# A change to a kernel

A Trainium2 kernel in raw Bass. Each change is traced through the code before it is run; then its result is given, and at the end why.

## The inputs

The reference program's inputs, by name, type and shape:

~~~text
x: float32 [12500, 64]
src: int32 [412500]
dst: int32 [412500]
edge_attr_4: float32 [412500, 4]
L0_gnn_weight: float32 [64, 64]
L1_gnn_Wm1: float32 [132, 64]
L1_gnn_bm1: float32 [64]
L1_gnn_gm1: float32 [64]
L1_gnn_betm1: float32 [64]
L1_gnn_Wm2: float32 [64, 64]
L1_gnn_bm2: float32 [64]
L1_gnn_gm2: float32 [64]
L1_gnn_betm2: float32 [64]
L1_gnn_Wu1: float32 [128, 64]
L1_gnn_bu1: float32 [64]
L1_gnn_gu1: float32 [64]
L1_gnn_betu1: float32 [64]
L1_gnn_Wu2: float32 [64, 64]
L1_gnn_bu2: float32 [64]
L1_gnn_gu2: float32 [64]
L1_gnn_betu2: float32 [64]
~~~

## The kernel

This version passes the check below. Parts that the changes do not touch are left out, as marked.

~~~python
from contextlib import ExitStack
import numpy as np
import concourse.bass as bass
from concourse import mybir
F32 = mybir.dt.float32
BF16 = mybir.dt.bfloat16
I32 = mybir.dt.int32
U16 = mybir.dt.uint16
ALU = mybir.AluOpType
ACT = mybir.ActivationFunctionType
AX = mybir.AxisListType.X
ds = bass.ds
P = 128
N, D, E = 12500, 64, 412500
NCH = -(-N // P)
NC = NCH + 1
NFAKE = NCH * P
NROW = NC * P
COLS = 3224
# ... lines 20 to 24 left out
REC = 8
# ... lines 26 to 43 left out
def build(nc, x, src, dst, attr, w0t, wm1, bm1, gm1, betm1, wm2, bm2, gm2, betm2,
# ... lines 45 to 57 left out
    with ctx:
# ... lines 59 to 61 left out
        def sem(name):
            s = nc.alloc_semaphore(name)
            phase_sems.append(s)
            return s
# ... lines 66 to 71 left out
        HA = sb("HA", [P, NC * (D + AGW)])
# ... lines 73 to 77 left out
        iota_b = sb("iota_b", [P, P], BF16)
# ... lines 79 to 113 left out
        def consume(eng, s, n=1):
            eng.wait_ge(s, n)
            eng.sem_inc(s, -n)
        def bcast(a, n):
            return a.unsqueeze(2).to_broadcast([a.shape[0], a.shape[1], n])
        s_c, s_p, s_ld, s_ip = sem("c_v"), sem("c_p"), sem("c_ld"), sem("c_ip")
        with nc.Block() as block:
# ... lines 121 to 140 left out
            def _(v):
# ... lines 142 to 144 left out
                v.tensor_copy(iota_b[:, :], iota_i[:, :]).then_inc(s_c, 1)
# ... lines 146 to 155 left out
        def layernorm(v, link, mean, var, tmp):
            link(v.tensor_reduce(mean, X[:, :, :], AX, ALU.add))
            link(v.tensor_scalar(mean, mean, 1.0 / D, None, ALU.mult))
            link(v.tensor_tensor(H3, X[:, :, :], bcast(mean, D), ALU.subtract))
# ... lines 160 to 172 left out
        def artanh_finish(v, link, z, lnp, lnm, sel, t1, t2, o):
            link(v.tensor_tensor(o, lnp, lnm, ALU.subtract))
# ... lines 175 to 181 left out
            link(v.tensor_tensor(t2, t2, o, ALU.subtract))
# ... lines 183 to 194 left out
        s_v, s_a, s_t, s_w, s_st = (sem(f"n0_{k}") for k in "vatws")
# ... lines 196 to 200 left out
        with nc.Block() as block:
# ... lines 202 to 210 left out
            def _(v):
# ... lines 212 to 221 left out
                with v.Fori(0, NIT) as i:
# ... lines 223 to 263 left out
            def _(a):
                a.wait_ge(s_v, 7)
                a.activation(RT, VA, ACT.Sqrt).then_inc(s_a, 1)
                with a.Fori(0, NIT) as i:
# ... lines 268 to 273 left out
                a.activation(LP, RT, ACT.Ln, bias=1.0).then_inc(s_a, 1)
                a.activation(LM, RT, ACT.Ln, bias=1.0, scale=-1.0).then_inc(s_a, 1)
# ... lines 276 to 280 left out
                a.activation(LP, RT, ACT.Ln, bias=1.0).then_inc(s_a, 1)
                a.activation(LM, RT, ACT.Ln, bias=1.0, scale=-1.0).then_inc(s_a, 1)
            @block.tensor
            def _(t):
                t.wait_ge(s_st, 32)
                with t.Fori(0, NIT) as i:
# ... lines 287 to 295 left out
        end_phase()
        top[0] = 0
        d_i = HA[:, 0:COLS].bitcast(I32)
        S = HA[:, COLS:COLS + COLS // 2].bitcast(BF16)
        PC = HA[:, COLS + COLS // 2:3 * COLS].bitcast(BF16).rearrange("p (j c) -> p j c", c=3)
        J = 26
        NS = COLS // J
        L = 8
        NW = 4
        GJ = J // 2
        CH = 15
        DUMP = NBLK * P * TB
        assert COLS == NS * J and NS % 2 == 0
        assert J * P + (L - 1) * NC <= NW * P * L and NW * P * L == 2 * P * TB
        WS = NW * P
        MID = WS * L // 2
        DH = [take(J * WS // 2, BF16) for _ in range(2)]
        s_i = big[:, 0:COLS].bitcast(I32)
        junk = big[:, COLS:2 * COLS]
        lo_i = junk.bitcast(I32)
        junk_b = junk[:, 0:COLS // 2].bitcast(BF16)
        junk_a = junk[:, COLS // 2:COLS].bitcast(BF16)
        EX = [take(J * CH * L // 2, BF16) for _ in range(2)]
        EX4 = [e.rearrange("p (j c l) -> p j c l", c=CH, l=L) for e in EX]
        JNC = J * NC // 2
        B = [HA[:, 3 * COLS + b * JNC:3 * COLS + (b + 1) * JNC].bitcast(BF16) for b in range(2)]
        assert 3 * COLS + 2 * JNC <= NC * (D + AGW)
        B3 = [x.rearrange("p (j c) -> p j c", c=NC) for x in B]
        prod = take(J * NC)
        attb = [take(J * 4) for _ in range(2)]
        rem = take(J * 4)
        PA = [take(J * 12 // 2, BF16).rearrange("p (j q a) -> p j q a", q=3, a=4) for _ in range(2)]
        OHL = [take(J * L // 2, BF16).rearrange("p (j l) -> p j l", l=L) for _ in range(2)]
        same = take(2 * GJ * GJ // 2, BF16)
        same4 = same.rearrange("p (g j k) -> p g j k", g=2, j=GJ)
        earlier_f = take(GJ * GJ)
        earlier = take(GJ * GJ // 2 + 1, BF16)[:, 0:GJ * GJ]
        wp = [take(J) for _ in range(2)]
        sel, seg_f = take(J), [take(J) for _ in range(2)]
        q_i, sg_i, l_i = (take(J, I32) for _ in range(3))
        stage = [take(NW * L * REC) for _ in range(2)]
        stage4 = [z.rearrange("p (w l c) -> p w l c", l=L, c=REC) for z in stage]
        ix = [take(NW, I32) for _ in range(2)]
        ACTD = 12
        apart = [[take(WS // 2, BF16) for _ in range(ACTD)] for _ in range(2)]
        iota_w = take(WS // 2, BF16)
        crow = take(NW * CH * L // 2, BF16)
        crow4 = crow.rearrange("p (w c l) -> p w c l", c=CH, l=L)
        tri_b, ones_b = take(P // 2, BF16), take(P // 2, BF16)
        n_i = take(NC, I32)
        n8, gpos = take(NC), [take(NC) for _ in range(2)]
        INC, ANC, STEP = take(NC + 1), take(NC + 2), take(NC + 1)
        hit = take(NW * (NC + 1))
        hit3 = hit.rearrange("p (w c) -> p w c", w=NW)
        g8, dsum, dest = take(NW), take(NW), [take(NW) for _ in range(2)]
        late = HA[:, 3 * COLS + 2 * JNC:NC * (D + AGW)]
        zeros = late[:, P:P + J * 4]
        CD = 58
        idc_i = late[:, P + J * 4:P + J * 4 + TCOL].bitcast(I32)
        early = [J * WS // 2]
        def take_early(words, dt=F32):
            a = big[:, early[0]:early[0] + words]
            early[0] += words
            assert early[0] <= J * WS
            return a if dt == F32 else a.bitcast(dt)
        over, nthr = take_early(NC), take_early(NC)
        cnt, tiles, incl, zc = [take_early(NC) for _ in range(4)]
        tot_i = take_early(NC, I32)
        tri = take_early(P)
        tgrid_i, tgrid, idc = take_early(TCOL, I32), take_early(TCOL), take_early(TCOL)
        blank = late[:, 0:P]
        assert TB * REC == P
        blank3 = blank.rearrange("p (t w) -> p t w", w=REC)
        RT = [ps[:, b * 512:b * 512 + 384] for b in range(2)]
        Y = [ps[:, 1024 + b * 512:1024 + b * 512 + NW * CH * L] for b in range(2)]
        Y4 = [y.rearrange("p (w c l) -> p w c l", c=CH, l=L) for y in Y]
        A2 = ps[:, 2048:2048 + 2 * NC].rearrange("p (g c) -> p g c", g=2)
        l_f = ps[:, 2560:2560 + J]
        zps = ps[:, 2560 + J:2561 + J].to_broadcast([P, NC])
        s_v, s_cnt, s_cntd, s_tot, s_mm, s_pool, s_ld, s_bl, s_clr, s_blank, s_cnta, s_over = (
            sem(f"so_{k}") for k in ("v", "cnt", "cntd", "tot", "mm", "pool", "ld", "bl", "clr", "blank", "cnta", "over"))
        s_c, s_sq = sem("so_chain"), sem("so_square")
        b_rdy, rt_rdy, l_rdy, pa_rdy, d_rdy, da_rdy, e_rdy, y_rdy, st_rdy, seg_rdy = (
            sem(f"so_{k}") for k in ("b", "rt", "l", "pa", "d", "da", "e", "y", "st", "seg"))
        scat = sem("so_scat")
# ... lines 381 to 387 stand in the diff
            @block.sync
            def _(sp):
                sp.wait_ge(s_v, 2)
                for t_, a_ in ((s_i, src), (d_i, dst)):
                    sp.dma_start(t_[0:P - 1, :], a_[0:(P - 1) * COLS].rearrange("(p j) -> p j", p=P - 1)).then_inc(s_ld, 16)
                    sp.dma_start(t_[P - 1:P, 0:LASTE], a_[(P - 1) * COLS:E].rearrange("(p j) -> p j", p=1)).then_inc(s_ld, 16)
                sp.wait_ge(s_bl, 4)
                sp.dma_start(rec_d.rearrange("(k p t) w -> p k (t w)", p=P, t=TB),
                             blank.unsqueeze(1).to_broadcast([P, NBLK + 2, TB * REC])).then_inc(s_blank, 16)
                sp.dma_start(rec2_blk[NBLK:NBLK + 2].rearrange("k p w -> p k w"),
                             blank.unsqueeze(1).to_broadcast([P, 2, TB * REC])).then_inc(s_blank, 16)
                def rest(b, s):
                    a0 = attr[0:(P - 1) * COLS, :].rearrange("(p j) w -> p (j w)", p=P - 1)
                    sp.dma_start(attb[b][0:P - 1, :], a0[:, ds(s * (J * 4), J * 4)]).then_inc(att_in[b], 16)
                def load(b, s):
                    consume(sp, att_free[b])
                    rest(b, s)
                    a1 = attr[(P - 1) * COLS:E, :].rearrange("(a j) w -> a (j w)", a=1)
                    sp.dma_start(attb[b][P - 1:P, :], a1[:, ds(s * (J * 4), J * 4)]).then_inc(att_in[b], 16)
                with sp.Fori(0, FULL // 2) as i:
                    for b in range(2):
                        load(b, i * 2 + b)
                load(0, FULL - 1)
                for s in range(FULL, NS):
                    b, n = s % 2, max(LASTE - s * J, 0)
                    consume(sp, att_free[b])
                    rest(b, s)
                    if n > 0:
                        sp.dma_start(attb[b][P - 1:P, n * 4:J * 4], zeros[0:1, 0:(J - n) * 4]).then_inc(s_z, 16)
                        sp.wait_ge(s_z, 16)
                        e0 = (P - 1) * COLS + s * J
                        sp.dma_start(attb[b][P - 1:P, 0:n * 4], attr[e0:e0 + n, :].rearrange("(a j) w -> a (j w)", a=1)
                                     ).then_inc(att_in[b], 16)
                    else:
                        sp.dma_start(attb[b][P - 1:P, :], zeros[0:1, :]).then_inc(att_in[b], 16)
                    if s == FULL:
                        sp.wait_ge(s_v, 21)
                        sp.dma_start(ids_d.rearrange("(p c) -> p c", p=P), idc_i).then_inc(s_ld, 16)
                        sp.wait_ge(s_ld, 80)
                        sp.dma_start(ids[0:1, :], ids_d.rearrange("(a n) -> a n", a=1)).then_inc(s_ld, 16)
                        sp.wait_ge(s_ld, 96)
            @block.vector
            def _(v):
# ... lines 431 to 443 left out
                link(v.tensor_copy(S, lo_i))
                with v.Fori(0, CD) as c:
                    v.tensor_scalar(junk_b, S, iota_f[:, ds(c, 1)], None, ALU.is_equal, ALU.add,
# ... lines 447 to 450 left out
                v.tensor_tensor(cnt[:, CD:NC], over[:, CD - 1:NC - 1], over[:, CD:NC], ALU.subtract).then_inc(s_clr, 1)
# ... lines 452 to 461 left out
                link(v.tensor_scalar(PC[:, :, 2], lo_i, -1.0, None, ALU.mult))
                for w in range(NW):
                    v.tensor_scalar(iota_w[:, w * P:(w + 1) * P], iota_f[:, :], float(w * P - WS // 2), None, ALU.add)
                    v.tensor_scalar(g8[:, w:w + 1], iota_p[:, 0:1], float(L), float(w * P * L - MID), ALU.mult, ALU.add)
                v.wait_ge(s_pool, 5)
                v.tensor_copy(tri_b, tri)
                v.tensor_copy(ones_b, ones[:, :])
                v.tensor_copy(earlier, earlier_f)
                v.memset(crow, 0.0)
                for z in stage:
                    v.memset(z, 0.0)
                link(v.tensor_copy(tgrid, tgrid_i))
                for c, value in enumerate((-1.0, float(N // P * P), float(N % P))):
                    v.memset(crow4[0:1, :, c, :], value)
                v.memset(ANC[:, 0:1], 0.0)
                v.memset(ps[:, 2560 + J:2561 + J], 0.0)
                v.memset(ANC[:, NC + 1:NC + 2], float(DUMP + MID))
                link(v.memset(INC[:, 0:1], float(-MID)))
                v.wait_ge(s_mm, 1)
                link(v.tensor_scalar(tot_i, ps[:, 0:NC], float(2 * P - 1 + L - 1), None, ALU.add))
                link(v.tensor_scalar(tot_i, tot_i, 8, 1, ALU.logical_shift_right, ALU.logical_shift_left))
                link(v.tensor_copy(tiles, tot_i))
                link(v.tensor_tensor_scan(incl, tiles, zc, 0.0, ALU.add, ALU.add))
                link(v.tensor_tensor(gpos[0], incl, tiles, ALU.subtract))
                link(v.tensor_scalar(gpos[0], gpos[0], float(P), None, ALU.mult))
                for c in range(TCOL):
                    last = v.tensor_scalar(junk[:, c * NC:(c + 1) * NC], incl, tgrid[:, c:c + 1], None,
                                           ALU.is_le, ALU.add, accum_out=idc[:, c:c + 1])
                link(last)
                link(v.tensor_scalar(idc_i, idc, float(NC - 1), None, ALU.min))
                assert k[0] == 21, k
                count = [0]
                def go(ins):
                    count[0] += 1
                    ins.then_inc(s_c, 1)
                    return count[0]
                def need(n):
                    v.wait_ge(s_c, n)
                def settle():
# ... lines 501 to 511 stand in the diff
                                           cols.unsqueeze(2).to_broadcast([P, 2, GJ, GJ]), ALU.is_equal))
                    need(n)
                    m = same.rearrange("p (g m) -> p g m", g=2)
                    n = go(v.tensor_tensor(m, m, earlier.unsqueeze(1).to_broadcast([P, 2, GJ * GJ]), ALU.mult))
                    need(n)
                    go(v.tensor_reduce(wp[b], same.rearrange("p (j k) -> p j k", k=GJ), AX, ALU.add))
                def attributes(b):
                    consume(v, att_in[b], 32)
                    consume(v, pa_free[b])
                    a3 = attb[b].rearrange("p (j a) -> p j a", a=4)
                    r3 = rem.rearrange("p (j a) -> p j a", a=4)
                    need(go(v.tensor_copy(PA[b][:, :, 0, :], a3)))
                    need(go(v.tensor_tensor(r3, a3, PA[b][:, :, 0, :], ALU.subtract)))
                    v.sem_inc(att_free[b], 1)
                    need(go(v.tensor_copy(PA[b][:, :, 1, :], r3)))
                    need(go(v.tensor_tensor(r3, r3, PA[b][:, :, 1, :], ALU.subtract)))
                    need(go(v.tensor_copy(PA[b][:, :, 2, :], r3)))
                    v.sem_inc(pa_rdy, 1)
                def take_out(b):
                    consume(v, y_rdy)
                    v.sem_inc(da_free[b], 1)
                    v.sem_inc(e_free[b], 1)
                    consume(v, st_free[b])
                    go(v.tensor_copy(ix[b], dest[b]))
                    go(v.tensor_copy(stage4[b][:, :, :, 0], Y4[b][:, :, 0, :]))
                    go(v.tensor_reduce(stage4[b][:, :, :, 1], Y4[b][:, :, 1:3, :].rearrange("p w c l -> p w l c"),
                                       AX, ALU.add))
                    n = go(v.tensor_reduce(stage4[b][:, :, :, 2:6],
                                           Y4[b][:, :, 3:CH, :].rearrange("p w (q a) l -> p w l a q", a=4), AX, ALU.add))
                    need(n)
                    v.sem_inc(y_free[b], 1)
                    v.sem_inc(st_rdy, 1)
                def supertile(b, s, first=False, last=False):
                    consume(v, rt_rdy)
                    n_all = RT[b][:, 256:256 + NC]
                    need(go(v.tensor_scalar(n_i, n_all, float(L - 1), None, ALU.add)))
                    need(go(v.tensor_scalar(n_i, n_i, 3, 3, ALU.logical_shift_right, ALU.logical_shift_left)))
                    need(go(v.tensor_copy(n8, n_i)))
                    need(go(v.tensor_tensor_scan(INC[:, 1:NC + 1], n8, zps, float(-MID), ALU.add, ALU.add)))
                    a2 = go(v.tensor_tensor(A2, INC[:, 0:NC].unsqueeze(1).to_broadcast([P, 2, NC]),
                                            RT[b][:, 0:256].rearrange("p (g c) -> p g c", g=2)[:, :, 0:NC], ALU.add))
                    go(v.tensor_tensor(gpos[1 - b], gpos[b], n_all, ALU.add))
                    need(a2)
                    n = go(v.tensor_tensor(prod.rearrange("p (g j c) -> p g j c", g=2, j=GJ),
# ... lines 556 to 561 stand in the diff
                    li = go(v.tensor_scalar(l_i, q_i, L - 1, None, ALU.bitwise_and))
                    need(sg)
                    seg = go(v.tensor_copy(seg_f[b], sg_i))
                    need(li)
                    lf = go(v.tensor_copy(l_f, l_i))
                    need(seg)
                    v.sem_inc(seg_rdy, 1)
                    need(lf)
                    need(go(v.tensor_tensor(OHL[b], iota_b[:, 0:L].unsqueeze(1).to_broadcast([P, J, L]),
                                            l_f.unsqueeze(2).to_broadcast([P, J, L]), ALU.is_equal)))
                    v.sem_inc(l_rdy, 1)
                    for j in range(J - ACTD):
                        n = go(v.tensor_scalar(DH[b][:, j * WS:(j + 1) * WS], iota_w, seg_f[b][:, j:j + 1], None, ALU.is_equal))
                    if not first:
                        take_out(1 - b)
# ... lines 577 to 583 stand in the diff
                    go(v.tensor_tensor(STEP, ANC[:, 1:NC + 2], ANC[:, 0:NC + 1], ALU.subtract))
                    need(go(v.tensor_tensor(hit3, INC.unsqueeze(1).to_broadcast([P, NW, NC + 1]),
                                            g8.unsqueeze(2).to_broadcast([P, NW, NC + 1]), ALU.is_le)))
                    need(go(v.tensor_tensor(hit3, hit3, STEP.unsqueeze(1).to_broadcast([P, NW, NC + 1]), ALU.mult)))
                    need(go(v.tensor_reduce(dsum, hit3, AX, ALU.add)))
                    go(v.tensor_tensor(dest[b], dsum, g8, ALU.add))
# ... lines 590 to 596 stand in the diff
                supertile(1, 1)
                with v.Fori(1, NS // 2 - 1) as i:
                    for b in range(2):
                        supertile(b, i * 2 + b)
                supertile(0, NS - 2)
                supertile(1, NS - 1, last=True)
                take_out(1)
                settle()
            @block.tensor
            def _(t):
                t.wait_ge(s_cntd, 1)
                t.matmul(ps[:, 0:NC], ones[:, :], cnt, start=True, stop=True).then_inc(s_mm, 1)
                for b in range(2):
                    for z in (da_free, e_free, y_free):
                        t.sem_inc(z[b], 1)
                def ranks(b):
                    consume(t, b_rdy)
                    for j in range(GJ):
                        t.matmul(RT[b][:, 0:NC], tri_b, B3[b][:, j, :], start=(j == 0), stop=(j == GJ - 1))
                    for j in range(GJ, J):
                        t.matmul(RT[b][:, 128:128 + NC], tri_b, B3[b][:, j, :], start=(j == GJ), stop=False)
                    for j in range(GJ):
                        t.matmul(RT[b][:, 128:128 + NC], ones_b, B3[b][:, j, :], start=False, stop=(j == GJ - 1))
                    for j in range(J):
                        m = t.matmul(RT[b][:, 256:256 + NC], ones_b, B3[b][:, j, :], start=(j == 0), stop=(j == J - 1))
                    m.then_inc(rt_rdy, 1)
                def place(b):
                    consume(t, y_free[b])
                    consume(t, e_rdy)
                    consume(t, d_rdy)
                    consume(t, da_rdy)
                    for w in range(NW):
                        o = Y[b][:, w * CH * L:(w + 1) * CH * L]
                        t.matmul(o, ones_b, crow[:, w * CH * L:(w + 1) * CH * L], start=True, stop=False)
                        for j in range(J):
                            m = t.matmul(o, DH[b][:, j * WS + w * P:j * WS + (w + 1) * P],
# ... lines 633 to 643 stand in the diff
            def _(a):
                a.wait_ge(s_clr, 3)
                a.wait_ge(s_v, 4)
                with a.Fori(0, NC - CD) as c:
                    a.activation(junk_a, S, ACT.Sign, bias=nthr[:, ds(c + (CD - 1), 1)],
                                 accum_out=over[:, ds(c + (CD - 1), 1)]).then_inc(s_cnta, 1)
                    a.wait_ge(s_cnta, 1)
                    a.sem_inc(s_cnta, -1)
                a.sem_inc(s_over, 1)
                def segments(b):
                    consume(a, seg_rdy)
                    consume(a, da_free[b])
                    for n in range(ACTD):
                        j = J - ACTD + n
                        a.activation(apart[b][n], iota_w, ACT.Square, scale=-1.0, bias=seg_f[b][:, j:j + 1]).then_inc(s_sq, 1)
                    for n in range(ACTD):
                        j = J - ACTD + n
                        a.wait_ge(s_sq, n + 1)
                        last = a.activation(DH[b][:, j * WS:(j + 1) * WS], apart[b][n], ACT.Relu, scale=-1.0, bias=1.0)
                    last.then_inc(da_rdy, 1)
                    a.sem_inc(s_sq, -ACTD)
                with a.Fori(0, NS // 2) as i:
                    for b in range(2):
                        segments(b)
            @block.gpsimd
            def _(gp):
                gp.memset(tri, 0.0).then_inc(s_pool, 1)
                gp.memset(earlier_f, 1.0).then_inc(s_pool, 1)
                gp.wait_ge(s_pool, 2)
                gp.affine_select(out=tri, in_=tri, compare_op=ALU.is_ge, fill=1.0,
                                 base=0, pattern=[[-1, P]], channel_multiplier=1).then_inc(s_pool, 1)
                e3 = earlier_f.rearrange("p (j k) -> p j k", k=GJ)
                gp.affine_select(out=e3, in_=e3, compare_op=ALU.is_gt, fill=0.0,
                                 base=0, pattern=[[1, GJ], [-1, GJ]], channel_multiplier=0).then_inc(s_pool, 1)
                gp.iota(tgrid_i, [[2, TCOL]], base=0, channel_multiplier=2 * TCOL).then_inc(s_pool, 1)
                for b in range(2):
                    gp.sem_inc(pa_free[b], 1)
                    gp.sem_inc(st_free[b], 1)
                gp.wait_ge(s_blank, 32)
                def spread(b, s):
                    consume(gp, l_rdy)
                    consume(gp, pa_rdy)
                    consume(gp, e_free[b])
                    gp.tensor_tensor(EX4[b][:, :, 0:3, :], PC[:, ds(s * J, J), :].unsqueeze(3).to_broadcast([P, J, 3, L]),
                                     OHL[b].unsqueeze(2).to_broadcast([P, J, 3, L]), ALU.mult).then_inc(e_done, 1)
                    gp.tensor_tensor(EX4[b][:, :, 3:CH, :],
                                     PA[b].rearrange("p j q a -> p j (q a)").unsqueeze(3).to_broadcast([P, J, 12, L]),
                                     OHL[b].unsqueeze(2).to_broadcast([P, J, 12, L]), ALU.mult).then_inc(e_done, 1)
                    consume(gp, e_done, 2)
                    gp.sem_inc(e_rdy, 1)
                    gp.sem_inc(pa_free[b], 1)
                def scatter(b, s):
                    consume(gp, st_rdy)
                    if not isinstance(s, int) or s > 0:
                        hold(gp, "p", scat, s * (16 * NW))
                        gp.sem_inc(st_free[1 - b], 1)
# ... lines 700 to 712 stand in the diff
            link(v.tensor_copy(table[:, :, 0, :], src))
            link(v.tensor_tensor(tmp, src, table[:, :, 0, :], ALU.subtract))
            link(v.tensor_copy(table[:, :, 1, :], tmp))
            link(v.tensor_tensor(tmp, tmp, table[:, :, 1, :], ALU.subtract))
            link(v.tensor_copy(table[:, :, 2, :], tmp))
        OTP = ps[:, 0:1024].bitcast(BF16)
        XS = ps[:, 1024:2048].rearrange("p (t d) -> p t d", d=D)
        XSF = ps[:, 1024:2048]
        X2 = ps[:, 2048:2048 + 3 * TB]
        RECT = ps[:, 2560:2560 + P]
        E1P = ps[:, 3072:4096]
        class Pass:
            def __init__(self, name, row):
                self.row = row
                self.G = [take(TB * row) for _ in range(2)]
                self.rec = [take(TB * REC) for _ in range(2)]
                self.idx = [take(TB, I32) for _ in range(2)]
                self.O = [take(TB * P // 2, BF16) for _ in range(2)]
                self.OT = take(TB * P // 2, BF16)
                two = lambda k: [sem(f"{name}_{k}{b}") for b in range(2)]
                self.rec_in, self.idx_rdy, self.gath, self.g_free, self.stored, self.oh, self.ot_used = (
                    two(k) for k in ("rec", "idx", "gath", "gfree", "stored", "onehot", "oused"))
                self.ot_done, self.ot_cp, self.xs_done, self.xs_free = (
                    sem(f"{name}_{k}") for k in ("otdone", "otcp", "xsdone", "xsfree"))
        def load_records(sp, q, extra=()):
            for b in range(2):
                sp.dma_start(q.rec[b], rec2_blk[b]).then_inc(q.rec_in[b], 16)
            with sp.Fori(0, NBLK // 2) as i:
                for b in range(2):
                    hold(sp, "s", q.oh[b], i + 1)
                    hold(sp, "s", q.idx_rdy[b], i + 1)
                    for e in extra:
                        hold(sp, "s", e[b], i + 1)
                    sp.dma_start(q.rec[b], rec2_blk[ds(i * 2 + (2 + b), 1), :, :].rearrange("k p w -> p (k w)")
                                 ).then_inc(q.rec_in[b], 16)
            for b in range(2):
                sp.wait_ge(q.rec_in[b], 16 * (NBLK // 2 + 1))
        def indices(a, q, b, i):
            hold(a, "a", q.rec_in[b], i * 16 + 16)
            a.activation(q.idx[b], q.rec[b].rearrange("p (t w) -> p t w", w=REC)[:, :, 1], ACT.Copy
                         ).then_inc(q.idx_rdy[b], 1)
        def gathers(gp, q, table):
            with gp.Fori(0, NBLK // 2) as i:
# ... lines 756 to 763 left out
        def onehots(v, q, b, i):
            hold(v, "v", q.rec_in[b], i * 16 + 16)
            hold(v, "v", q.ot_used[b], i + 1)
            for t in range(TB):
                last = v.tensor_scalar(q.O[b][:, t * P:(t + 1) * P], iota_b[:, :], q.rec[b][:, t * REC:t * REC + 1],
                                       None, ALU.is_equal)
# ... lines 770 to 809 left out
        q2t = take(NC).unsqueeze(2)
        s_v, s_in = sem("t0_v"), sem("t0_in")
# ... lines 812 to 842 left out
        two = lambda k: [sem(f"l0_{k}{b}") for b in range(2)]
        idx_rdy, sb_in, sb_free = (two(k) for k in ("idx", "sb", "sbfree"))
        rec_in, rec_free, slot_rdy, gath, g_rdy, g_free, stored = (
            [sem(f"l0_{k}{g}") for g in range(4)] for k in ("rec", "recfree", "slot", "gath", "grdy", "gfree", "stored"))
        xs_rdy, xs_free = two("xs"), two("xsfree")
# ... lines 848 to 859 left out
        def each_block(eng, body, part=None):
            for q in range(4):
                with eng.Fori(PARTS[q], PARTS[q + 1]) as i:
# ... lines 863 to 889 left out
        with nc.Block() as block:
            @block.sync
            def _(sp):
# ... lines 893 to 896 left out
                def spread(g, i, k, last=False, end=False):
                    b = g % 2
                    consume(sp, slot_rdy[g])
                    sp.dma_start(slots_d[ds(k, 1), :].rearrange("k (p t) -> p (k t)", p=P), slot[g]).then_inc(slot_st, 16)
                    sp.dma_start(rec2_blk[ds(k, 1), :, :].rearrange("k p w -> p (k w)"), rec[g]).then_inc(kept[g], 16)
                    consume(sp, slot_st, 16)
                    consume(sp, sb_free[b])
                    sp.dma_start(SB[b], slots_d[ds(k, 1), :].to_broadcast([P, TB * P])).then_inc(sb_in[b], 16)
                    if not end:
                        consume(sp, rec_free[g])
                        consume(sp, kept[g], 16)
                        sp.dma_start(rec3[g], rec_tile[ds(k + 4, 1), :, :, :].rearrange("k p t w -> p (k t) w")
                                     ).then_inc(rec_in[g], 16)
                each_block(sp, spread)
# ... lines 911 to 929 left out
            def _(a):
# ... lines 931 to 942 left out
                def part_functions(q):
# ... lines 944 to 947 left out
                    a.activation(W1[:, 0:n], R2[:, c], ACT.Ln, bias=1.0).then_inc(s_logs, 1)
                    a.activation(W2[:, 0:n], R2[:, c], ACT.Ln, bias=1.0, scale=-1.0).then_inc(s_logs, 1)
# ... lines 950 to 968 left out
            def _(v):
                def onehot(b):
                    consume(v, sb_in[b], 16)
                    v.tensor_scalar(OT[b], SB[b], iota_p[:, 0:1], None, ALU.is_equal).then_inc(s_oh, 1)
# ... lines 973 to 994 left out
                def part_weights(q):
# ... lines 996 to 1005 left out
                    link(v.tensor_tensor(w1, w1, w2, ALU.subtract))
# ... lines 1007 to 1019 left out
        s_v, s_a, s_t = sem("w_v"), sem("w_a"), sem("w_t")
        with nc.Block() as block:
# ... lines 1022 to 1042 left out
            def _(a):
                a.activation(W2, R2, ACT.Square, accum_out=ssq).then_inc(s_a, 1)
# ... lines 1045 to 1047 left out
                a.activation(lp, ssq, ACT.Ln, bias=1.0).then_inc(s_a, 1)
                a.activation(lm, ssq, ACT.Ln, bias=1.0, scale=-1.0).then_inc(s_a, 1)
                a.wait_ge(s_v, 27)
                a.activation(R2, R2, ACT.Exp, scale=-1.0).then_inc(s_a, 1)
# ... lines 1052 to 1055 left out
        class Sums:
            def __init__(self, name, width):
# ... lines 1058 to 1061 left out
                two = lambda k: [sem(f"{name}_{k}{b}") for b in range(2)]
                self.inn, self.oh, self.mm, self.freed = (two(k) for k in ("in", "oh", "mm", "free"))
# ... lines 1064 to 1093 left out
        def each_block(eng, body):
            with eng.Fori(0, NBLK // 4) as i:
# ... lines 1096 to 1099 left out
        def weighted_onehots(eng, who, g, i, tiles):
            hold(eng, who, in4[g], i * 32 + 32)
            hold(eng, who, w_in[g], i * 2 + 1)
            for n in tiles:
                last = eng.tensor_scalar(O4[g][:, n * P:(n + 1) * P], iota_f[:, :],
                                         rec4[g][:, n * REC:n * REC + 1], wl[g][:, n:n + 1], ALU.is_equal, ALU.mult)
            last.then_inc(oh4[g], 1)
        with nc.Block() as block:
# ... lines 1108 to 1111 left out
            def _(a):
                def weights(g, i):
                    hold(a, "a", u0.mm[g % 2], i * 4 + (2 + g // 2 * 2))
                    a.activation(wl[g], R2[:, ds(i * (4 * TB) + g * TB, TB)], ACT.Copy).then_inc(w_in[g], 1)
                    a.activation(wneg[g], R2[:, ds(i * (4 * TB) + g * TB, TB)], ACT.Copy, scale=-1.0).then_inc(w_in[g], 1)
                    hold(a, "a", in4[g], i * 32 + 32)
                    hold(a, "a", w_in[g], i * 2 + 2)
                    for n in range(POOL0, ACT0):
                        a.activation(apart[n - POOL0], iota_f[:, :], ACT.Square, scale=-1.0,
                                     bias=rec4[g][:, n * REC:n * REC + 1]).then_inc(s_apart, 1)
                    for n in range(POOL0, ACT0):
                        a.wait_ge(s_apart, n - POOL0 + 1)
                        last = a.activation(O4[g][:, n * P:(n + 1) * P], apart[n - POOL0], ACT.Relu,
                                            scale=wneg[g][:, n:n + 1], bias=wl[g][:, n:n + 1])
# ... lines 1126 to 1129 left out
            def _(sp):
# ... lines 1131 to 1138 left out
                with sp.Fori(1, NBLK // 4) as i:
# ... lines 1140 to 1144 left out
            def _(v):
# ... lines 1146 to 1154 left out
                with v.Fori(0, NBLK // 4) as i:
# ... lines 1156 to 1181 left out
        s_v, s_a = sem("m_v"), sem("m_a")
# ... lines 1183 to 1235 left out
        with nc.Block() as block:
            @block.sync
            def _(sp):
# ... lines 1239 to 1243 left out
                sp.dma_start(bm1b, bm1.rearrange("(a n) -> a n", a=1).to_broadcast([P, D])).then_inc(s_wd, 16)
# ... lines 1245 to 1249 left out
            def _(v):
# ... lines 1251 to 1254 left out
                with v.Fori(0, NIT) as i:
# ... lines 1256 to 1260 left out
                    link(v.tensor_tensor(SA3, PAB[:, :, 0:D], bm1b.unsqueeze(1).to_broadcast([P, CPI, D]), ALU.add))
# ... lines 1262 to 1266 left out
            def _(a):
                with a.Fori(0, NIT) as i:
# ... lines 1269 to 1271 left out
            def _(t):
                t.wait_ge(s_wd, 80)
                with t.Fori(0, NIT) as i:
# ... lines 1275 to 1307 left out
        two = lambda k: [sem(f"l1_{k}{b}") for b in range(2)]
        four = lambda k: [sem(f"l1_{k}{g}") for g in range(4)]
        idx_rdy, sb_in, sb_free, xs_rdy, xs_free, e_st, bn_free = (
            two(k) for k in ("idx", "sb", "sbfree", "xs", "xsfree", "est", "bnfree"))
# ... lines 1312 to 1315 left out
        def every_block(eng, body):
            for g in range(4):
                body(g, 0, g, g == 0)
            with eng.Fori(1, NBLK // 4) as i:
# ... lines 1320 to 1323 left out
        with nc.Block() as block:
            @block.sync
            def _(sp):
# ... lines 1327 to 1334 left out
                def spread(g, i, k, first=False, last=False, end=False):
                    b = g % 2
                    consume(sp, sb_free[b])
                    sp.dma_start(SB[b], slots_d[ds(k, 1), :].to_broadcast([P, TB * P])).then_inc(sb_in[b], 16)
                    if not end:
                        consume(sp, rec_free[g], 2)
                        sp.dma_start(rec[g], rec2_blk[ds(k + 4, 1), :, :].rearrange("k p w -> p (k w)")
                                     ).then_inc(rec_in[g], 16)
                every_block(sp, spread)
# ... lines 1344 to 1358 left out
            def _(a):
# ... lines 1360 to 1376 left out
                def step(g, i, k, first=False, last=False, end=False):
# ... lines 1378 to 1383 left out
                    if not first:
# ... lines 1385 to 1395 left out
            def _(t):
# ... lines 1397 to 1417 left out
                def step(g, i, k, first=False, last=False, end=False):
                    consume(t, ot_rdy)
                    chunks = chunks_of(t, k * (TB // 2))
                    for q in range(4):
# ... lines 1422 to 1427 left out
                        if q == 1 and not first:
# ... lines 1429 to 1439 left out
            def _(v):
# ... lines 1441 to 1443 left out
                def onehot(b):
                    consume(v, sb_in[b], 16)
                    v.tensor_scalar(OT[b], SB[b], iota_p[:, 0:1], None, ALU.is_equal).then_inc(s_oh, 1)
# ... lines 1447 to 1455 left out
                def step(g, i, k, first=False, last=False, end=False):
# ... lines 1457 to 1477 left out
                    if not first:
# ... lines 1479 to 1485 left out
        def batchnorm_edges(name, gamma, beta, scale, shift, bias=None, pad_of=None):
# ... lines 1487 to 1490 left out
            with nc.Block() as block:
                @block.sync
                def _(sp):
                    n = 0
                    for t_, a_ in ((g, gamma), (be, beta)) + (((bi, bias),) if bias is not None else ()):
                        for h in range(2):
                            sp.dma_start(t_[h * D:(h + 1) * D, :], a_.rearrange("(n a) -> n a", a=1)).then_inc(s_d, 16)
                    sp.wait_ge(s_d, 96 if bias is not None else 64)
# ... lines 1499 to 1505 left out
                def _(a):
                    a.wait_ge(s_v, 15)
                    a.activation(t3, t2, ACT.Sqrt).then_inc(s_a, 1)
                    if pad_of is None:
                        a.wait_ge(s_v, 25)
                        a.activation(zpad[:, :], shift, ACT.Relu).then_inc(s_a, 1)
                @block.vector
                def _(v):
# ... lines 1514 to 1532 left out
                    link(v.tensor_tensor(t2, sums[:, 1:2], t1, ALU.subtract))
                    link(v.tensor_scalar(t2, t2, 0.0, None, ALU.max))
                    link(v.tensor_scalar(t2, t2, EPS, None, ALU.add))
                    v.wait_ge(s_d, 96 if bias is not None else 64)
                    if bias is None:
# ... lines 1538 to 1543 left out
                    link(v.tensor_tensor(scale, g, t2, ALU.mult))
                    link(v.tensor_tensor(t1, sums[:, 0:1], bi, ALU.subtract))
                    link(v.tensor_tensor(t1, t1, scale, ALU.mult))
                    link(v.tensor_tensor(shift, be, t1, ALU.subtract))
# ... lines 1548 to 1559 left out
        with nc.Block() as block:
            @block.sync
            def _(sp):
# ... lines 1563 to 1570 left out
                with sp.Fori(1, NBLK // 4) as i:
# ... lines 1572 to 1576 left out
            def _(a):
                for b in range(2):
                    a.sem_inc(y_mm[b], 1)
                def relu(g, i):
# ... lines 1581 to 1583 left out
                    a.activation(Z[b], E1[g], ACT.Relu, bias=shift1[:, :], scale=scale1[:, :]).then_inc(y_z[b], 1)
                each_block(a, relu)
            @block.tensor
            def _(t):
                t.wait_ge(s_wd, 32)
                with t.Fori(0, NBLK // 2) as i:
# ... lines 1590 to 1597 left out
            def _(v):
# ... lines 1599 to 1601 left out
                with v.Fori(0, NBLK // 2) as i:
# ... lines 1603 to 1610 left out
        batchnorm_edges("bn2", gm2, betm2, scale2[:, :], shift2[:, :], bias=bm2, pad_of=zpad)
# ... lines 1612 to 1620 left out
        s_v, s_t = sem("v_v"), sem("v_t")
# ... lines 1622 to 1641 left out
        def plain_onehots(eng, b, tiles):
            for n in tiles:
                last = eng.tensor_scalar(u1.O[b][:, n * P:(n + 1) * P], iota_f[:, :],
                                         u1.rec[b][:, n * REC:n * REC + 1], None, ALU.is_equal)
            last.then_inc(u1.oh[b], 1)
        with nc.Block() as block:
            @block.gpsimd
            def _(gp):
# ... lines 1650 to 1656 left out
                with gp.Fori(1, NBLK // 2) as i:
# ... lines 1658 to 1660 left out
            def _(sp):
# ... lines 1662 to 1666 left out
                with sp.Fori(0, NBLK // 2 - 1) as i:
# ... lines 1668 to 1672 left out
            def _(a):
                def relu1(b, i):
# ... lines 1675 to 1677 left out
                    a.activation(Z[b], E1[b], ACT.Relu, bias=shift1[:, :], scale=scale1[:, :]).then_inc(v_z[b], 1)
                def relu2(b, i):
                    hold(a, "a", v_s[b], i + 1)
                    a.activation(MSG[b], MSG[b], ACT.Relu).then_inc(u1_msg[b], 1)
# ... lines 1682 to 1686 left out
                with a.Fori(1, NBLK // 2 - 1) as i:
# ... lines 1688 to 1695 left out
            def _(t):
                for b in range(2):
                    t.sem_inc(u1.freed[b], 1)
                def product(b, i, first=False):
                    hold(t, "t", v_z[b], i + 1)
                    if not first:
# ... lines 1702 to 1716 left out
                product(0, 0, first=True)
                product(1, 0, first=True)
# ... lines 1719 to 1721 left out
                with t.Fori(1, NBLK // 2 - 1) as i:
# ... lines 1723 to 1730 left out
            def _(v):
# ... lines 1732 to 1736 left out
                def shifted(b, i):
# ... lines 1738 to 1740 left out
                    v.tensor_tensor(MSG[b].rearrange("p (n w) -> p n w", w=P), YP[b].rearrange("p (n w) -> p n w", w=P),
                                    s_f.unsqueeze(1).to_broadcast([P, TB // 2, P]), ALU.add).then_inc(v_s[b], 1)
# ... lines 1743 to 1747 left out
                with v.Fori(1, NBLK // 2) as i:
# ... lines 1749 to 1767 left out
        s_w, s_wd, s_cp, s_bn, s_v, s_a, s_o, s_out = (sem(f"f_{k}") for k in ("w", "wd", "cp", "bn", "v", "a", "o", "out"))
# ... lines 1769 to 1771 left out
        def node_stats(v, link, Y, mv, gamma, beta, sc, sh, s_act, count):
# ... lines 1773 to 1782 left out
            link(v.tensor_tensor(sh, beta, t1, ALU.subtract))
        with nc.Block() as block:
# ... lines 1785 to 1793 left out
            def _(v):
# ... lines 1795 to 1798 left out
                with v.Fori(0, NIT) as i:
# ... lines 1800 to 1808 left out
            def _(t):
                t.wait_ge(s_wd, 128)
                with t.Fori(0, NIT) as i:
# ... lines 1812 to 1821 left out
            def _(a):
                a.wait_ge(s_wd, 128)
                with a.Fori(0, NIT) as i:
# ... lines 1825 to 1827 left out
                    a.activation(Y1[:, ds(i * W, W)], ps[:, 2048:2048 + W], ACT.Identity, bias=colp[:, 0:1]).then_inc(f_y, 1)
# ... lines 1829 to 1831 left out
        s_v, s_a = sem("f2_v"), sem("f2_a")
        with nc.Block() as block:
            @block.scalar
            def _(a):
                with a.Fori(0, NIT) as i:
                    a.activation(stage, Y1[:, ds(i * W, W)], ACT.Relu, bias=sh1, scale=sc1).then_inc(f_z, 1)
                    hold(a, "a", f_mm, i + 1)
                    a.activation(Y2[:, ds(i * W, W)], ps[:, 0:W], ACT.Identity, bias=colp[:, 1:2]).then_inc(f_y, 1)
# ... lines 1840 to 1842 left out
            def _(t):
                with t.Fori(0, NIT) as i:
# ... lines 1845 to 1856 left out
        with nc.Block() as block:
            @block.scalar
            def _(a):
                with a.Fori(0, NIT) as i:
                    a.activation(stage, Y2[:, ds(i * W, W)], ACT.Relu, bias=sh2, scale=sc2).then_inc(f_z, 1)
                    hold(a, "a", f_add, i + 1)
            @block.tensor
            def _(t):
                with t.Fori(0, NIT) as i:
# ... lines 1866 to 1870 left out
            def _(v):
                XF = X[:, :, :].rearrange("p c d -> p (c d)")
                with v.Fori(0, NIT) as i:
# ... lines 1874 to 1906 left out
~~~

## The check

Each version is built for the chip and then run in the instruction-level simulator with its race detector on. The run must end, and the outputs must be finite and agree with the reference within bounds. A version can fail by a data race, a semaphore race, a deadlock, NaN or inf, wrong values, a read of memory that it has not written, or a refusal by the build. The simulator fills memory that was never written with NaN and refuses most reads of bytes that still belong to an earlier tile.

## Change 1, to the kernel above

~~~diff
--- before.py
+++ after.py
@@ -381,7 +381,8 @@
         two = lambda k: [sem(f"so_{k}{b}") for b in range(2)]
         att_in, att_free, pa_free, da_free, e_free, y_free, st_free = (
             two(k) for k in ("att", "attfree", "pafree", "dafree", "efree", "yfree", "stfree"))
-        s_z, e_done = sem("so_z"), sem("so_edone")
+        b_free = two("bfree")
+        s_z, b_done, e_done = sem("so_z"), sem("so_bdone"), sem("so_edone")
         FULL = LASTE // J
         assert FULL % 2 == 1 and FULL < NS - 2
         with nc.Block() as block:
@@ -501,11 +502,6 @@
                     need(count[0])
                     v.sem_inc(s_c, -count[0])
                     count[0] = 0
-                def flags(b, s):
-                    n = go(v.tensor_tensor(B3[b], iota_b[:, 0:NC].unsqueeze(1).to_broadcast([P, J, NC]),
-                                           S[:, ds(s * J, J)].unsqueeze(2).to_broadcast([P, J, NC]), ALU.is_equal))
-                    need(n)
-                    v.sem_inc(b_rdy, 1)
                 def before(b, s):
                     cols = S[:, ds(s * J, J)].rearrange("p (g j) -> p g j", g=2)
                     n = go(v.tensor_tensor(same4, cols.unsqueeze(3).to_broadcast([P, 2, GJ, GJ]),
@@ -556,6 +552,7 @@
                                            B[b].rearrange("p (g j c) -> p g j c", g=2, j=GJ),
                                            A2.unsqueeze(2).to_broadcast([P, 2, GJ, NC]), ALU.mult))
                     need(n)
+                    v.sem_inc(b_free[b], 1)
                     need(go(v.tensor_reduce(sel, prod.rearrange("p (j c) -> p j c", c=NC), AX, ALU.add)))
                     need(go(v.tensor_tensor(q_i, sel, wp[b], ALU.add)))
                     sg = go(v.tensor_scalar(sg_i, q_i, 3, None, ALU.arith_shift_right))
@@ -577,7 +574,6 @@
                     need(n)
                     v.sem_inc(d_rdy, 1)
                     if not last:
-                        flags(1 - b, s + 1)
                         before(1 - b, s + 1)
                         attributes(1 - b)
                     need(go(v.tensor_tensor(ANC[:, 1:NC + 1], gpos[b], INC[:, 0:NC], ALU.subtract)))
@@ -590,7 +586,6 @@
                     settle()
                 for b in range(2):
                     v.sem_inc(att_free[b], 1)
-                flags(0, 0)
                 before(0, 0)
                 attributes(0)
                 supertile(0, 0, first=True)
@@ -633,11 +628,11 @@
                                          EX[b][:, j * CH * L:(j + 1) * CH * L], start=False, stop=(j == J - 1))
                     m.then_inc(y_rdy, 1)
                 ranks(0)
+                ranks(1)
                 with t.Fori(0, NS // 2 - 1) as i:
                     for b in range(2):
-                        ranks(1 - b)
                         place(b)
-                ranks(1)
+                        ranks(b)
                 place(0)
                 place(1)
             @block.scalar
@@ -700,13 +695,29 @@
                     for w in range(NW):
                         gp.indirect_dma_start(rec_d, bass.IndirectOffsetOnAxis(ix[b][:, w:w + 1], 0),
                                               stage[b][:, w * L * REC:(w + 1) * L * REC], None).then_inc(scat, 16)
+                def flags(b, s, first=False):
+                    if not first:
+                        consume(gp, b_free[b])
+                    gp.tensor_tensor(B3[b], iota_b[:, 0:NC].unsqueeze(1).to_broadcast([P, J, NC]),
+                                     S[:, ds(s * J, J)].unsqueeze(2).to_broadcast([P, J, NC]), ALU.is_equal).then_inc(b_done, 1)
+                    consume(gp, b_done)
+                    gp.sem_inc(b_rdy, 1)
+                gp.wait_ge(s_v, 4)
+                flags(0, 0, first=True)
+                flags(1, 1, first=True)
                 spread(0, 0)
+                flags(0, 2)
                 spread(1, 1)
                 scatter(0, 0)
-                with gp.Fori(1, NS // 2) as i:
+                flags(1, 3)
+                with gp.Fori(1, NS // 2 - 1) as i:
                     for b in range(2):
                         spread(b, i * 2 + b)
                         scatter(1 - b, i * 2 + (b - 1))
+                        flags(b, i * 2 + (b + 2))
+                for s in range(NS - 2, NS):
+                    spread(s % 2, s)
+                    scatter(1 - s % 2, s - 1)
                 scatter(1, NS - 1)
                 gp.wait_ge(scat, 16 * NW * NS)
         def piece3(v, link, src, tmp, table):
~~~

### Trace

1. The diff, hunk by hunk.
   - Hunk 1 adds `b_free` (two semaphores) and `b_done` (one).
   - Hunk 2 removes the Vector `flags`, which wrote `B3[b]` from `iota_b` and `S` and incremented `b_rdy`.
   - Hunk 3 adds `v.sem_inc(b_free[b], 1)` after the `prod` multiply.
   - Hunks 4 and 5 remove the calls `flags(1 - b, s + 1)` and `flags(0, 0)`.
   - Hunk 6 changes the tensor queue to `ranks(0)`, `ranks(1)`, then `place(b)`, `ranks(b)` in the loop. It touches RT[0] in bank 0 and RT[1] in bank 1.
   - Hunk 7 puts `flags` on gpsimd behind `gp.wait_ge(s_v, 4)`, with flags two supertiles ahead, and peels the last two supertiles.

2. Counts. NS = 3224 / 26 = 124, and NC = 98 + 1 = 99.
   - Gpsimd flags cover s = 0, 1, 2, 3. The loop i = 1..60 gives s = 2i + b + 2, so 4, 5 at i = 1 and 122, 123 at i = 60. That is 124 flags.
   - Spreads: 0, 1, then 2..121 in the loop, then 122, 123.
   - Scatters: 0; then at i = 1, b = 0 gives `scatter(1, 1)` and b = 1 gives `scatter(0, 2)`; the loop ends at 120, the peel does 121 and 122, and the final call does 123.
   - Tensor ranks: 2 + 61 * 2 = 124. Places: 122 + 2.
   The counts agree with the 124 supertiles.

3. Does the steady state deadlock? Gpsimd `flags(0, 2)` consumes `b_free[0]`, which supertile 0 increments before `l_rdy`; `spread(0, 0)` has already consumed that `l_rdy`, so the wait is met. `flags(1, 3)` needs supertile 1 past its `prod`, which needs `rt_rdy` from the up-front `ranks(1)`. Supertile 2 needs `ranks(0)` for s = 2, issued after `place(0)`, whose `d_rdy`, `da_rdy` and `e_rdy` belong to supertile 0. At the end, supertiles 122 and 123 use ranks issued in trip i = 60, and each `b_free` keeps one unused increment. No cycle appears.

4. Steady-state reuse of B and RT. `B3[b]` for s + 2 is written after `b_free[b]`, which follows `need(n)` on `prod`. That multiply reads `B[b]`, and it came after `consume(v, rt_rdy)`, so the matmuls that read `B3[b]` have finished too. RT[b] for s + 2 is written after `b_rdy`, hence after the same `need(n)`. The counter `s_c` reaches n only when every earlier `go` has completed, so the A2 add and the `gpos[1 - b]` add, both readers of RT[b], are done. The loop body is ordered.

5. Can `b_rdy` or `rt_rdy` standing at 2 let a wait be met by the wrong increment? `b_rdy` rises only from gpsimd, each time after `consume(gp, b_done)`. `rt_rdy` rises only from the last matmul of each `ranks`, and the Trainium skill says matmuls start and complete in program order. The first wait is met by the first increment in both cases.

6. New operands on gpsimd: `B3[b]`, `iota_b` and `S` are SBUF bf16, with no PSUM operand. `iota_b` was written in an earlier Block. S is written by `link(v.tensor_copy(S, lo_i))`; its link number falls in omitted lines, but the scalar queue also waits `s_v` 4 before its activation reads S. The range of B, from 3 * COLS, lies clear of S, PC and `late`. Three more semaphores are small beside the 256 on the core, of which some are reserved, though the total in use cannot be formed from the printed lines.

7. The removed `flags(0, 0)` carried an order of its own. It stood after the whole Vector setup, past `assert k[0] == 21, k`, so its `b_rdy` increment told the tensor queue that the setup was complete. What does the new first `b_rdy` wait for? On gpsimd: the `s_pool` work, `gp.wait_ge(s_blank, 32)`, `gp.wait_ge(s_v, 4)`, then the compare. `s_blank` follows the sync queue's `s_ld` issues, behind `s_v` 2, and `s_bl` 4. No printed line from the `PC[:, :, 2]` link onward increments `s_bl`, so that increment comes earlier in the Vector queue, or in omitted lines before it.

8. What does the first `ranks(0)` read? `tri_b`, in `t.matmul(RT[b][:, 0:NC], tri_b, B3[b][:, j, :], ...)`, and `ones_b`. These are written by `v.tensor_copy(tri_b, tri)` and `v.tensor_copy(ones_b, ones[:, :])`, with no increment of their own.
   Counting links backward from 21: `idc_i` 21, `last` 20, gpos 19 and 18, `incl` 17, `tiles` 16, the shift 15, `tot_i` 14, INC 13, `tgrid` 12. The PC link is therefore 11, and the `tri_b` copy lies between links 11 and 12. A wait on `s_v` 4 says nothing about it.

9. Could the tensor queue's own waits cover it? Before `ranks(0)` it does `t.wait_ge(s_cntd, 1)` and the totals matmul. No printed line between the PC link and `v.wait_ge(s_mm, 1)` increments `s_cntd`, and Vector waits there for that matmul, so the increment precedes the copies. In `ranks(0)` the only wait is `consume(t, b_rdy)`. Nothing orders the write of `tri_b` or `ones_b` before the matmul's read.

10. Bank 0 has the same gap. The totals matmul writes `ps[:, 0:NC]`, and Vector reads it in `v.tensor_scalar(tot_i, ps[:, 0:NC], ...)` at link 14. RT[0] is `ps[:, 0:384]`, so `ranks(0)` overwrites the same 99 columns on all partitions with `start=True`. The matmul's `s_mm` increment orders the write before the read, but no semaphore orders the read before the next write. If `ranks(0)` lands first, the totals are replaced by ranks. If they overlap, the Trainium skill says a TensorE write and a Vector access on one bank and quadrant raise a collision.

11. Is the window real? Gpsimd can finish `flags(0, 0)` while Vector and scalar are still counting in the loops over `CD` and `NC - CD`. Then `b_rdy` is already up when `s_cntd` arrives, and `ranks(0)` follows the totals matmul directly, while Vector still has the PC link, the `iota_w` and `g8` fills and the copies ahead of it.

12. Weighing. The steady rotation, the counts and the new operands hold. The startup does not: `tri_b`, `ones_b` and bank 0 are shared between the tensor and Vector queues with no order. Stale or unwritten `tri_b` bytes and wrong tile totals would be consequences. The missing order holds on every schedule, so the race detector is expected to object first.

Verdict before the run: it fails with a data race (chance of passing: 4 in 100).

### Result

The version was refused by the build.

~~~text
AssertionError: tensor_tensor on nc.gpsimd: is_equal with in0 dt.bfloat16, in1 dt.bfloat16 and out dt.bfloat16 has no Pool-engine datapath: with a floating-point out the Pool engine runs only pow, or add, subtract and mult on floating-point inputs (neuron-cc: NCC_IBIR766 "the Pool engine only supports pow/add/subtract/mult for float TensorTensor", or NCC_IXCG966 / NCC_IXCG083 when in0 is a 32- or 64-bit integer); use nc.vector.tensor_tensor
  line 1915, in kernel: build(nc, *args)
  line 663, in build: @block.gpsimd
  line 706, in _: flags(0, 0, first=True)
  line 701, in flags: gp.tensor_tensor(B3[b], iota_b[:, 0:NC].unsqueeze(1).to_broadcast([P, J, NC]),
~~~

## Trying a fix

The build refuses the first `gp.tensor_tensor` of the new gpsimd `flags`, reached from `flags(0, 0, first=True)`: `is_equal` with bf16 inputs and a bf16 output. With a floating-point output the Pool engine runs only pow, add, subtract and mult in a tensor_tensor. Hunk 7 moved a legal Vector compare there; trace step 6 checked memory and dtype, not the operation. The repair needs the same 0/1 flags on gpsimd: a subtract, which is zero exactly on equality, then a `tensor_scalar` compare with 0.0, with a `b_done` wait between. The two mults in `spread` are legal. The refusal also hid the startup gap of steps 7 to 11: `s_v` 4 precedes the `tri_b` and `ones_b` copies and the totals read at link 14. Waiting for 21 restores the order that the removed `flags(0, 0)` carried.

~~~diff
--- before.py
+++ after.py
@@ -700,8 +700,10 @@
                         consume(gp, b_free[b])
                     gp.tensor_tensor(B3[b], iota_b[:, 0:NC].unsqueeze(1).to_broadcast([P, J, NC]),
-                                     S[:, ds(s * J, J)].unsqueeze(2).to_broadcast([P, J, NC]), ALU.is_equal).then_inc(b_done, 1)
+                                     S[:, ds(s * J, J)].unsqueeze(2).to_broadcast([P, J, NC]), ALU.subtract).then_inc(b_done, 1)
+                    consume(gp, b_done)
+                    gp.tensor_scalar(B[b], B[b], 0.0, None, ALU.is_equal).then_inc(b_done, 1)
                     consume(gp, b_done)
                     gp.sem_inc(b_rdy, 1)
-                gp.wait_ge(s_v, 4)
+                gp.wait_ge(s_v, 21)
                 flags(0, 0, first=True)
                 flags(1, 1, first=True)
~~~

Subtract is on the message's list, and unequal small integers leave a nonzero bf16 difference, so the second compare gives the old flags. The wait for 21 puts every setup copy and the bank 0 read before the first `b_rdy`; Vector's setup needs only `s_pool` from gpsimd, raised earlier, so no cycle forms. The main risk is that the build also refuses the Pool `tensor_scalar` compare. A smaller one is `rt_rdy` standing at 2. Passing is more likely than not. Chance of passing: 77 in 100.

The patched version passed the check.

The run confirms that the build takes a Pool subtract and a Pool `tensor_scalar` compare into bf16, and that the outputs stay within bounds; the patched version was not run on a chip. The patch cures the refusal. It gives up the early startup fill of B, and 21 is later than the 14 that the shared reads need. No run tested the refusal's cure with the wait left at 4, so the need for a later wait rests on the printed lines and not on a run.

## Why change 1 failed

The rule that decides the case comes from the message and concerns `tensor_tensor` alone: on Pool, a floating-point output restricts the operator. Before the change the same operands and shapes stood in `v.tensor_tensor`, and being on Vector protected them. The passing run shows that the restriction does not reach the `tensor_scalar` form of the compare.

On a chip. The build refuses this version, so no program exists and nothing reaches a chip.

The trace in hindsight. Step 6 fell short. It judged the new operands by memory space and dtype, "are SBUF bf16, with no PSUM operand", and did not ask whether Pool can run the operator. The printed code gave a hint: gpsimd's two printed `tensor_tensor` lines before the change, in `spread`, use `ALU.mult`, while the compare stood on Vector.

Step 12 carried the error on: its statement that "the new operands hold" passed over the operator, and it ranked a race first, though a refusal while the kernel is built precedes any simulator run.

The failing version never reached the simulator, so no run shows the race of steps 8 to 10. By the printed lines it holds: `tot_i` is link 14, the `tri_b` and `ones_b` copies come before link 12, and a wait on `s_v` 4 orders none of them. The patched version passed with that gap closed, which agrees with those steps but does not prove them.

To carry over. When an elementwise instruction moves from Vector to gpsimd, check its operator and instruction form with the output and input dtypes against what the Pool engine runs, not only whether its operands lie in SBUF. Do this before tracing order, because a refusal by the build comes first.
